# A change to a kernel

A Trainium2 kernel in Tile. Each change is traced through the code before it is run; then its result is given, and at the end why.

## The inputs

From the reference program:

~~~python
kernel_name = 'mk_adj_resnorm_d1_adj_64_67bb22'
def setup_inputs(seed: int = 0):
    np.random.seed(seed)
    _w = jnp.asarray
    def _rec_inputs():
        import jax
        import jax.numpy as jnp
        _gk = jax.random.key(seed)
        x = -0.000929 + 1 * jax.random.normal(jax.random.fold_in(_gk, 1), (8, 2048, 64), jnp.float32)
        _w = (1.0 + jnp.arange(2048, dtype=jnp.float32)) ** -0.5
        _w = _w / _w.mean()
        _pij = jnp.clip(0.00390625 * _w[:, None] * _w[None, :], 0.0, 1.0)
        _a = jax.random.uniform(jax.random.fold_in(_gk, 2), (2048, 2048)) < _pij
        adj = _a.astype(jnp.int32)
        return x, adj
    x, adj = _rec_inputs()
    def _L0_gnn_setup():
        import jax, jax.numpy as jnp
        import numpy as np
        NEG = -1e+16
        LN_EPS = 1e-05
        def _gat_layer(h, mask, b):
            scores = jnp.einsum('...nd,...md->...nm', h, h)
            scores = jnp.where(mask, scores, NEG)
            attn = jax.nn.softmax(scores, axis=-1)
            return jnp.einsum('...nm,...md->...nd', attn, h) + b
        key = jax.random.key(seed)
        ks = jax.random.split(key, 6)
        B, N, C, H, D = (8, 2048, 64, 4, 64)
        x = jax.random.normal(ks[0], (B, N, C), dtype=jnp.float32)
        graph = jax.random.randint(ks[1], (N, N), 0, 2, dtype=jnp.int32)
        bnd_h = float(np.sqrt(6.0 / (C + D)))
        Wh = jax.random.uniform(ks[2], (H, D, C), jnp.float32, -bnd_h, bnd_h)
        bh = jnp.zeros((H, D), jnp.float32)
        bnd_o = float(np.sqrt(6.0 / (H * D + D)))
        Wo = jax.random.uniform(ks[3], (D, H * D), jnp.float32, -bnd_o, bnd_o)
        bo = jnp.zeros((D,), jnp.float32)
        gamma = jnp.ones((D,), jnp.float32)
        beta = jnp.zeros((D,), jnp.float32)
        return {'x': x, 'graph': graph, 'Wh': Wh, 'bh': bh, 'Wo': Wo, 'bo': bo, 'gamma': gamma, 'beta': beta}
    _L0_gnn_all = _L0_gnn_setup()
    _L0_gnn_in = {k: v for k, v in _L0_gnn_all.items() if k in ('Wh', 'bh', 'Wo', 'bo', 'gamma', 'beta', )}
    del _L0_gnn_all
    return {
        "x": x,
        "adj": adj,
        "L0_gnn_Wh": _L0_gnn_in["Wh"],
        "L0_gnn_bh": _L0_gnn_in["bh"],
        "L0_gnn_Wo": _L0_gnn_in["Wo"],
        "L0_gnn_bo": _L0_gnn_in["bo"],
        "L0_gnn_gamma": _L0_gnn_in["gamma"],
        "L0_gnn_beta": _L0_gnn_in["beta"],
    }
~~~

## The kernel

This version passes the check below. Parts that the changes do not touch are left out, as marked.

~~~python
from contextlib import ExitStack
import math
import concourse.bass as bass
import concourse.tile as tile
from concourse import mybir
from concourse.masks import make_identity
from concourse._compat import with_exitstack
F32 = mybir.dt.float32
I32 = mybir.dt.int32
BF16 = mybir.dt.bfloat16
U8 = mybir.dt.uint8
U16 = mybir.dt.uint16
AF = mybir.ActivationFunctionType
OP = mybir.AluOpType
# ... lines 15 to 20 left out
BASE = 59
SET = 13
# ... lines 23 to 28 left out
def general_kernel(ctx: ExitStack, tc: tile.TileContext, x, adj, Wh, bh, Wo, bo, gamma, beta, out):
    nc = tc.nc
    B, N, C = x.shape
    H, D, _ = Wh.shape
    P = 128
    NB = N // P
    GI = 2
    GR = GI * P
    NG = NB // GI
    HP = H // 2
    HALF = N // 2
    const = ctx.enter_context(tc.tile_pool(name="const", bufs=1))
# ... lines 41 to 45 left out
    def slot(dtype, name):
        return epool.tile([P, N], dtype, tag="e", name=name)
# ... lines 48 to 50 left out
    def evacuate(dst, src):
        turn[0] += 1
        if turn[0] % 2:
            nc.scalar.copy(dst, src)
        else:
            nc.vector.tensor_copy(dst, src)
    ident = const.tile([P, P], F32, name="ident")
    make_identity(nc, ident)
# ... lines 59 to 72 left out
    def transpose_x(bp, st):
        xT[bp] = big.tile([P, N], F32, tag="xT", name=f"xT{bp}", bufs=2)
        for c in range(N // 512):
            p = bank(f"px{bp}_{c}")
            for k in range(4):
                nc.tensor.transpose(p[:, k * P:(k + 1) * P],
                                    st[:, 4 * c + k].rearrange("p b d -> p (b d)"), ident)
# ... lines 80 to 94 left out
    for q in range(HP):
        nc.tensor.transpose(pw[:, q * P:(q + 1) * P], wst[:, q].rearrange("p r c -> p (r c)"), ident)
        nc.tensor.transpose(pw[:, 256 + q * D:256 + (q + 1) * D], wos[:, q * P:(q + 1) * P], ident[:D, :D])
# ... lines 98 to 101 left out
    h2T = big.tile([P, N], F32, name="h2T")
# ... lines 103 to 105 left out
    def load_mask(r):
# ... lines 107 to 109 left out
        nc.vector.tensor_tensor(diag, diag, ident, OP.add)
        bias[r] = const.tile([P, N], BF16, name=f"bias{r}")
        nc.gpsimd.tensor_scalar(bias[r], st, 0.0, NEG, OP.is_le, OP.mult)
    class Unit:
# ... lines 114 to 117 left out
        def prepare(self):
# ... lines 119 to 123 left out
            n, rows = self.n, slice(self.b2 * C, (self.b2 + 1) * C)
            w = whT[rows, self.hp * P:(self.hp + 1) * P]
            xt = xT[self.bp]
            self.hT = big.tile([P, N], F32, tag="hT", name=f"hT{n}")
            for c in range(N // 512):
                p = bank(f"ph{n}_{c}")
                nc.tensor.matmul(p, w, xt[rows, c * 512:(c + 1) * 512], start=True, stop=True)
                evacuate(self.hT[:, c * 512:(c + 1) * 512], p)
            self.hN = hNs[n % 2]
            for c in range(NB // 4):
                p = bank(f"pn{n}_{c}")
                for k in range(4):
                    m = 4 * c + k
                    nc.tensor.matmul(p[:, k * P:(k + 1) * P], xt[rows, m * P:(m + 1) * P], w,
# ... lines 138 to 141 left out
        def scores(self, g, step):
            n = self.n
            i, half = divmod(step, 2)
            r = g * GI + i
            if half == 0:
# ... lines 147 to 152 left out
            for c in range(HALF // 512):
                for j in range(2):
                    rows = slice(j * D, (j + 1) * D)
                    c0 = half * HALF + c * 512
                    nc.tensor.matmul(ps[j][:, c * 512:(c + 1) * 512], self.hT[rows, r * P:(r + 1) * P],
                                     self.hT[rows, c0:c0 + 512], start=True, stop=True)
            cols = slice(half * HALF, (half + 1) * HALF)
            for j in range(2):
                e, mx = self.E[g, i, j]
                nc.vector.tensor_tensor_reduce(
                    out=e[:, cols], in0=ps[j], in1=bias[r][:, cols], scale=-1.0,
                    scalar=mx[:, 0:1] if half else FMAX, op0=OP.add, op1=OP.min,
                    accum_out=mx[:, half:half + 1])
                if half:
                    nc.scalar.activation(e, e, AF.Exp, bias=mx[:, 1:2], scale=-1.0)
        def values(self, g, between):
            n = self.n
            O = [psum.tile([P, GR], F32, tag=f"o{j}", name=f"o{n}_{g}_{j}", bufs=1) for j in range(2)]
            def turned(m):
                p = bank(f"pt{n}_{g}_{m}")
                for j in range(2):
                    for i in range(GI):
                        k = (j * GI + i) * P
                        nc.tensor.transpose(p[:, k:k + P], self.E[g, i, j][0][:, m * P:(m + 1) * P], ident)
# ... lines 177 to 179 left out
                else:
                    nc.scalar.copy(t, p)
# ... lines 182 to 196 left out
            lo, hi = slice(0, D), slice(D, 2 * D)
# ... lines 198 to 204 left out
            nc.vector.tensor_scalar(z, z, b, None, OP.add)
            nc.vector.scalar_tensor_tensor(z, z, SLOPE, z, OP.mult, OP.max)
            return lambda: self.finish(g, z) if self.second else self.project(g, z)
        def project(self, g, z):
            p = bank(f"pp{self.n}_{g}")
            w = woT[:, self.hp, :]
            rows = slice(self.b2 * D, (self.b2 + 1) * D)
# ... lines 212 to 224 left out
        def finish(self, g, z):
            n, K = self.n, 2 * GI
            p = bank(f"pf{n}_{g}")
            for i in range(GI):
                nc.tensor.transpose(p[:, i * P:(i + 1) * P], z[:, i * P:(i + 1) * P], ident)
                r = (g * GI + i) * P
                nc.tensor.transpose(p[:, GR + i * P:GR + (i + 1) * P], xT[self.bp][:, r:r + P], ident)
            rows = p.rearrange("p (s k d) -> p s k d", s=2, d=D)
            y = work.tile([P, K, D], F32, tag="y", name=f"y{n}_{g}", bufs=2)
            def norm(src, tag):
                st = small.tile([P, 4, K], F32, tag="st", name=f"st{n}_{g}_{tag}", bufs=2)
                sq = work.tile([P, K, D], F32, tag="rz", name=f"sq{n}_{g}_{tag}")
                nc.vector.tensor_reduce(st[:, 0, :], src, AX.X, OP.add)
# ... lines 238 to 240 left out
                nc.vector.tensor_reduce(st[:, 1, :], sq, AX.X, OP.add)
                nc.vector.tensor_scalar(st[:, 2, :], st[:, 1, :], 1.0 / D, EPS, OP.mult, OP.add)
# ... lines 243 to 260 left out
    todo = [(u, g) for u in units for g in range(NG)]
# ... lines 262 to 264 left out
    for k, (u, g) in enumerate(todo):
# ... lines 266 to 277 left out
        if u.second and u.bp + 1 < B // 2:
            if g == NG - 5:
                xst = load_x(u.bp + 1)
            if g == NG - 3:
# ... lines 282 to 292 left out
def fast_kernel(ctx: ExitStack, tc: tile.TileContext, x, adj, Wh, bh, Wo, bo, gamma, beta, out, flag):
    nc = tc.nc
    B, N, C = x.shape
    H, D, _ = Wh.shape
    P = 128
    NB = N // P
    Q = B // 2
    HP = H // 2
    K1 = D + 1
    PW = 2 * K1
    ROW = Q * PW
    PO = 2 * (D + 1)
    NS = (N - BASE) // SET
    NG = (NS + 1) // 2
    M = SET * H
    GM = 2 * Q * SET
# ... lines 309 to 311 left out
    NR = (NS + FIRST - 1) // FIRST
    HALFN = N // 2
    NHB = (NS + S10 - 1) // S10
    assert NS * SET == N - BASE and HUB % 4 == 0 and BASE <= HUB <= 64 and NS % S10 == 0 and (NS - ROT) % S10 == 0
    def firsts(s0, n):
        while n > 0:
            a = (s0 + ROT) % NS
            w = min(n, NS - a)
            yield s0, BASE + a, w
            s0, n = s0 + w, n - w
    def spans(p0, n):
        for a, b, shift in ((0, BASE, 0), (BASE, BASE + NS - ROT, ROT), (BASE + NS - ROT, BASE + NS, ROT - NS), (BASE + NS, N, 0)):
# ... lines 324 to 326 left out
    def set0(g):
        return min(2 * g, NS - 2)
    def quad(m):
        s0 = min(4 * m, NS - 2)
        return s0, min(4, NS - s0)
    const = ctx.enter_context(tc.tile_pool(name="const", bufs=1))
    dram = ctx.enter_context(tc.tile_pool(name="scratch", bufs=1, space=bass.MemoryType.DRAM))
    stage = ExitStack()
    early = stage.enter_context(tc.tile_pool(name="early", bufs=1))
# ... lines 336 to 342 left out
    def half(k):
        return slice(k * 64, (k + 1) * 64)
    def rows_tile(name):
        return rowp.tile([P, Q, PW], F32, tag="rows", name=name)
    def sums(p):
        return slice(p * K1, (p + 1) * K1)
    nc.scalar.preload_act_table_set("natural_log_exp_and_others")
    ident = const.tile([P, P], F32, name="ident")
    make_identity(nc, ident)
    identb = const.tile([P, P], BF16, name="identb")
    nc.vector.tensor_copy(identb, ident)
# ... lines 354 to 356 left out
    gram = early.tile([P, H, P], F32, name="gram")
# ... lines 358 to 360 left out
    bob = early.tile([P, 2, D], F32, name="bob")
    gam = const.tile([P, D], F32, name="gam")
    bet = const.tile([P, D], F32, name="bet")
    table1 = dram.tile([N, ROW], F32, name="table1")
    table2 = dram.tile([N, ROW], F32, name="table2")
    NV = (NS + 7) // 8
    rall = const.tile([P, NG + 2, 8], F32, name="rall")
    rall2 = const.tile([P, NV + 1, 8], F32, name="rall2")
    xT = early.tile([P, Q, N], F32, name="xT")
    own = const.tile([P, Q, NS * SET], F32, name="own")
    ownh = const.tile([P, 2, 2 * HUB], F32, name="ownh")
    keysi = const.tile([P, NS], I32, name="keysi")
    index = const.tile([P, NS], I32, name="index")
    mask = const.tile([P, NS, M], U8, name="mask")
# ... lines 375 to 395 left out
    in_round = [min(FIRST, NS - FIRST * r) for r in range(NR)]
# ... lines 397 to 401 left out
    for r in range(2):
        nc.sync.dma_start(out=wnat[half(r)], in_=Wh.rearrange("h d c -> d h c"))
# ... lines 404 to 410 left out
    for k in range(2):
        nc.gpsimd.dma_start(out=bob[:, k, :], in_=bo.partition_broadcast(P))
# ... lines 413 to 417 left out
    nc.gpsimd.memset(gram, 0.0)
# ... lines 419 to 421 left out
    def make_powers():
        nc.gpsimd.memset(powers, 0.0)
        d = powers[:, :3 * (32 + S10)].rearrange("p (g c) -> p g c", g=3)[:, :, :S10]
        for k in range(SET):
            nc.gpsimd.affine_select(out=d, in_=d, pattern=[[0, 3], [-1, S10]], base=-S10 * k, channel_multiplier=1,
                                    compare_op=OP.not_equal, fill=float(N << k))
# ... lines 428 to 435 left out
        for h in range(2):
# ... lines 437 to 439 left out
            for at, node, n_ in spans(BASE, NS):
                nc.vector.memset(number[64:65, h, (node - h + 1) // 2:(node + n_ - h + 1) // 2], float(at - node))
    def weights():
        pw = two("pw")
        for h in range(H):
            for r in range(2):
                w = wnat[half(r), h, :]
                nc.tensor.matmul(pw[half(r), r, h * D:(h + 1) * D], w, w, start=True, stop=True)
                nc.tensor.matmul(pw[half(r), r, (H + h) * D:(H + h + 1) * D], w, ident[half(r), half(r)],
                                 start=True, stop=True)
        for r in range(2):
            nc.vector.tensor_copy(gram[half(r), :, half(r)], pw[half(r), r, :H * D].rearrange("c (h e) -> c h e", h=H))
            nc.scalar.copy(whT[half(r), :], pw[half(r), r, H * D:])
        po = two("po")
        for hp in range(HP):
            nc.tensor.matmul(po[:, 0, hp * D:(hp + 1) * D], wos[:, hp * P:(hp + 1) * P], ident[:D, :D], start=True, stop=True)
        nc.vector.tensor_copy(woT.rearrange("p q d -> p (q d)"), po[:, 0, :HP * D])
    def turn(tp, rows):
        for q in range(Q):
            nc.tensor.transpose(tp[:, q * P:(q + 1) * P], rows[:, q, 1:1 + P], ident)
    def leaky(cat, n, name):
        z = work.tile([P, HP, 2, n], F32, tag="z", name=name, bufs=3)
        for hp in range(HP):
            nc.scalar.activation(z[:, hp], cat[:, :, hp * n:(hp + 1) * n], AF.Identity, bias=bhp[:, hp:hp + 1], scale=1.0)
# ... lines 464 to 467 left out
    def project(ot, cat, n):
        for hp in range(HP):
            for s in range(2):
                for j in range(2):
                    h = 2 * hp + j
                    nc.tensor.matmul(cat[half(j), s, hp * n:(hp + 1) * n], whT[half(s), h * D:(h + 1) * D],
                                     ot[half(s), h, :], start=True, stop=True)
    spare = own.bitcast(BF16).rearrange("p q n -> p (q n)")
    hubm = spare[:HUB, :N]
    hubs = spare[:HUB, N:N + NS * SET]
# ... lines 478 to 495 left out
    def hub_sets(b):
        return b * S10, min(S10, NS - b * S10)
    def hub_by_sets(c):
        k = slice(c * SET // 4, (c + 1) * SET // 4)
        nc.scalar.copy(hubs.rearrange("n (s k) -> n s k", k=SET)[:, :, k],
                       hubm[:, BASE:].rearrange("n (k s) -> n s k", s=NS)[:, :, k])
# ... lines 502 to 514 left out
    def hub_columns():
        py = two("pyh")
        for t in range(2):
            for h in range(H):
                nc.tensor.matmul(py[:, t, h * 2 * HUB:(h + 1) * 2 * HUB], gram[:, h, :],
# ... lines 520 to 522 left out
    def turn_x(i):
        tp = two(f"px{i}")
        turn(tp[:, 0, :], xrow[i])
        nc.scalar.copy(xT[:, :, i * P:(i + 1) * P], tp[:, 0, :].rearrange("c (q n) -> c q n", q=Q))
    def hub_scores(i, t):
        sp = two(f"sh{i}_{t}")
        for k in range(2):
            for p in range(2):
                for r in range(2):
                    nc.tensor.matmul(sp[half(r), p, k * HW:(k + 1) * HW],
                                     xT[half(p), 2 * t + k, i * P + r * 64:i * P + (r + 1) * 64],
                                     yh[half(p), t, k * HW:(k + 1) * HW], start=True, stop=True)
# ... lines 535 to 540 left out
    def hub_values(i, t):
        for v in range(2):
            for k in range(2):
                for p in range(2):
                    for u in range(2):
                        c0 = (2 * p + k) * HW + (2 * v + u) * HV
                        nc.tensor.matmul(hubo[t][half(u), v, k * PO + p * K1:k * PO + (p + 1) * K1], es[t][:, c0:c0 + 64],
                                         xrow[i][:, 2 * t + k, sums(p)], start=(i == 0 and k == 0 and p == 0),
                                         stop=(i == NB - 1), skip_group_check=True)
    def hub_end(t):
        op = hubo[t][:, :, :2 * PO].rearrange("a v (k c) -> a v k c", k=2)
        r = rall[:, NG + t, :].rearrange("a (v k p) -> a v k p", v=2, k=2)
# ... lines 553 to 558 left out
    def hub_later(t, new):
        n = 2 * HUB
        osb = hub_osb[t]
        def turn_back():
            pt = bank[0]
            for v in range(2):
                for k in range(2):
                    nc.tensor.transpose(pt[:, (2 * v + k) * P:(2 * v + k + 1) * P], osb[:, v, k, :], ident)
            ot = held["oth", t] = work.tile([P, H, n], F32, tag="ot", name=f"otbh{t}")
            nc.scalar.copy(ot.rearrange("c h (w n) -> c h w n", w=8),
                           pt.rearrange("c (w n) -> c w n", w=8)[:, :, :HV].rearrange("c w (n h) -> c h w n", h=H))
        def through_heads():
            cat = new(f"cath{t}", "C")
            project(held.pop(("oth", t)), cat, n)
            z = held["zh", t] = leaky(cat, n, f"zh{t}")
            leak(z)
        def to_table():
            z = held.pop(("zh", t))
            ph = new(f"hh{t}", "S")
            for p in range(2):
                for hp in range(HP):
                    v = z[:, hp, p, :].rearrange("d (v k m) -> d k v m", v=2, k=2)
                    nc.tensor.matmul(ph[half(p), 0, :n], woT[:, hp, :], v, start=(hp == 0), stop=(hp == HP - 1))
            nc.vector.tensor_copy(ownh[:, t, :], ph[:, 0, :n])
            nc.tensor.transpose(ph[:n, 1, :P], ownh[:, t, :], ident)
            r = rowts[t]
            nc.vector.tensor_tensor(r[:n, 1:1 + P], ph[:n, 1, :P], bob[:n].rearrange("n p d -> n (p d)"), OP.add)
            dst = table2[:BASE, :].rearrange("n (q c) -> q n c", q=Q)
# ... lines 587 to 594 left out
    byset = adj[BASE:, :].rearrange("(k s) m -> k s m", s=NS)
    def load_adj(r, t, m):
        s0 = FIRST * r + S10 * t
        ns = min(S10, NS - s0)
# ... lines 599 to 609 left out
        if m == 1:
# ... lines 611 to 613 left out
            for h in range(2):
# ... lines 615 to 622 left out
                assert c + w <= NS
                ones_at(a[:np_, h, :7 * NS].rearrange("p (k c) -> p k c", c=NS)[:, 1:, c:c + w], [[-2 * ns, 6], [-2, w]], -2 * ns - f)
                n0 = BASE + NS + s0
# ... lines 626 to 628 left out
                ones_at(a[:np_, h, c:c + 6 * NS].rearrange("p (k c) -> p k c", c=NS)[:, :, :w], [[-2 * ns, 6], [-2, w]], -ns - f)
    def powers_of(ns, g):
        return powers[:ns * SET, g * 32:(g + 1) * 32]
    def keep_keys(dst, pk):
        w = HALFN // (SEG // 2)
        nc.scalar.copy(dst.rearrange("p (j q) -> p j q", q=w), pk.rearrange("p b c -> p (b c)").rearrange("p (q j) -> p j q", q=w))
    def make_keys(r, t3, new):
# ... lines 636 to 648 left out
        part = slice(2 * t3 * 32, (2 * t3 + 2) * 32)
        keep_keys(keys[r % 2][part, :], pk[part])
    def pick(r):
# ... lines 652 to 675 left out
        def slots():
            nc.vector.tensor_copy(over[:, 2 * r + 1:2 * r + 2], best[:, P - 1:P])
            pb = two(f"pb{r}")[:, 0, :] if r == 0 else bank[0]
            nc.tensor.transpose(pb[:, :P], best, ident)
            for c, a, n in runs:
                nc.vector.tensor_copy(keysi[:, a:a + n], pb[:, c:c + n])
            t = work.tile([P, 14, SET], I32, tag="member", name=f"spare{r}").rearrange("p s k -> p (s k)")
            nc.vector.tensor_scalar(index[:, s0:s0 + n_r], keysi[:, s0:s0 + n_r], N - 1, None, OP.bitwise_and)
            nc.vector.tensor_scalar(t[:, :n_r], keysi[:, s0:s0 + n_r], float(N), float(N), OP.is_lt, OP.mult)
            nc.vector.tensor_tensor(index[:, s0:s0 + n_r], index[:, s0:s0 + n_r], t[:, :n_r], OP.add)
        slots.turns = True
        todo.append(slots)
        def members(a, b):
            def job():
                w = b - a
                t = work.tile([P, 14, SET], I32, tag="member", name=f"member{a}")
                nc.vector.tensor_tensor(t[:, :w], keysi[:, a:b].unsqueeze(2).to_broadcast([P, w, SET]),
                                        bits.unsqueeze(1).to_broadcast([P, w, SET]), OP.bitwise_and)
                nc.vector.tensor_scalar(mask[:, a:b, :].rearrange("p s (k h) -> p (s k) h", h=H),
                                        t[:, :w].rearrange("p s k -> p (s k)").unsqueeze(2).to_broadcast([P, w * SET, H]),
                                        0.0, 255.0, OP.is_equal, OP.mult)
            return job
        for a in range(s0, s0 + n_r, 14):
            todo.append(members(a, min(a + 14, s0 + n_r)))
            todo[-1].later = a >= 14
        return todo
    rows = {}
# ... lines 703 to 713 stand in the diff
        s0, w = quad(m)
        t = held["x", m] = work.tile([P, 2 * GM], F32, tag="xo", name=f"xo{m}", bufs=2)
        src = xT[:, :, BASE:].rearrange("c q (k s) -> c s q k", s=NS)[:, s0:s0 + w]
        nc.gpsimd.tensor_copy(t[:, :w * Q * SET].rearrange("c (s q k) -> c s q k", s=w, q=Q), src)
# ... lines 718 to 729 stand in the diff
        for j in range(2):
            for q in range(Q):
                for p in range(2):
                    for r in range(2):
                        nc.tensor.matmul(sp[half(r), p, (q * 2 + j) * M:(q * 2 + j + 1) * M], xt[half(p), j, q, half(r)],
                                         y[half(p), (j * Q + q) * M:(j * Q + q + 1) * M], start=True, stop=True)
    def weigh(g, sp):
        e = es[g % 2]
        nc.vector.tensor_tensor(e[:, :16 * M].rearrange("p (a q n) -> p a q n", a=2, q=Q),
                                sp[:, :, :8 * M].rearrange("p a (q n) -> p a q n", q=Q),
                                mask[:, set0(g):set0(g) + 2, :].rearrange("p s n -> p (s n)").unsqueeze(1).unsqueeze(1)
                                .to_broadcast([P, 2, Q, 2 * M]), OP.subtract)
    def lift(g):
        e = es[g % 2]
        nc.scalar.activation(e[:, :16 * M], e[:, :16 * M], AF.Exp, bias=shifts[:, 0:1], scale=1.0)
    OQ = 256
    RC = 64 + M
    def values(g, op):
        e = es[g % 2]
        rw = [rows.pop((1, 2 * g + j)) for j in range(2)]
        for q in range(Q):
            for j in range(2):
                for p in range(2):
                    c0 = (p * 8 + q * 2 + j) * M
                    o0 = q // 2 * OQ + q % 2 * (D + 2) + p
                    nc.tensor.matmul(op[half(p), j, o0:o0 + K1], e[:, c0:c0 + 64], rw[j][:, q, sums(p)], start=True, stop=True)
    def invert(g, op):
        v = op.rearrange("a j (k c) -> a (j k) c", k=2)[:, :, :2 * (D + 2)].rearrange("a w (s c) -> a w s c", s=2)
        osb = held["o", g] = work.tile([P, 4, 2, D], F32, tag="osb", name=f"osb{g}")
        r = rall[:, g, :].rearrange("a (w s) -> a w s", w=4)
        for p in range(2):
# ... lines 761 to 767 stand in the diff
            nc.tensor.transpose(turned(op)[:, w, :], osb[:RC, w].rearrange("a s c -> a (s c)"), ident[:RC, :RC])
    def keep_values(g, op):
        ot = held["ot", g] = work.tile([P, H, GM], F32, tag="ot", name=f"otb{g}")
        v = turned(op)
        for p in range(2):
            nc.scalar.copy(ot.rearrange("c h (p w n) -> c p h w n", p=2, w=4)[:, p],
                           v[:, :, p * 64:p * 64 + M].rearrange("c w (n h) -> c h w n", h=H))
    def second_maps(g, ph):
        z = held.pop(("z", g))
        for hp in range(HP):
            for p in range(2):
                src = z[:, hp, :, p * 4 * SET:(p + 1) * 4 * SET].rearrange("k s (w n) -> k s w n", w=4)
                dst = ph[half(p), :].rearrange("k (w s n) -> k s w n", w=4, s=2)
                nc.tensor.matmul(dst, woT[:, hp, :], src, start=(hp == 0), stop=(hp == HP - 1))
    def keep_own(g, ph):
        t = held["own", g] = work.tile([P, GM], F32, tag="own", name=f"own{g}")
        nc.vector.tensor_copy(t, ph)
# ... lines 785 to 796 stand in the diff
    xbs = [early.tile([P, 8, D], F32, name="xb")]
    table3 = dram.tile([NV + 1, P, 8 * D], F32, name="table3")
    def nodes(v, ap, tile):
        four = tile.rearrange("(t n) b d -> n t b d", n=32)
        for a in range(2):
            s = 8 * v + 4 * a
            w = min(4, NS - s)
            if w <= 0:
                continue
            for t in range(4):
                p0 = t * 32 + a * SET
                rest = ap[2 * (t % 2) + t // 2::4, BASE:, :].rearrange("f (k s) c -> k f s c", s=NS)[1:, :, s:s + w, :]
                yield (tile[p0 + 1:p0 + SET].rearrange("p (f w) c -> p f (w c)", f=2)[:, :, :w * D],
                       rest.rearrange("k f s c -> k f (s c)"))
            for s1, node, n in firsts(s, w):
                for t in range(2):
                    k0 = s1 - s
                    yield (four[a * SET][2 * t:2 * t + 2].rearrange("u (f w) c -> u f (w c)", f=2)[:, :, k0 * D:(k0 + n) * D],
                           ap.rearrange("(f u v) n c -> v u f (n c)", f=2, u=2)[t, :, :, node * D:(node + n) * D])
    def load_own(v):
        t = xbs[v % len(xbs)]
        if v == NV:
            for p in range(2):
                nc.sync.dma_start(out=t[p * 64:p * 64 + HUB, :Q], in_=x[p::2, :HUB, :].rearrange("q n c -> n q c"))
# ... lines 821 to 823 left out
    def add_beta(v):
        t = xbs[v % len(xbs)]
        nc.gpsimd.tensor_tensor(t, t, bet.unsqueeze(1).to_broadcast([P, 8, D]), OP.add)
        nc.sync.dma_start(out=table3[v], in_=t.rearrange("p b d -> p (b d)"))
    todo = {}
    def more(n):
        for _ in range(n):
            if pieces:
                load_adj(*pieces.pop(0))
# ... lines 833 to 844 left out
    def some(n):
        for _ in range(n):
            if picks:
                picks.pop(0)()
# ... lines 849 to 854 left out
    for i in range(NB):
# ... lines 856 to 864 left out
        if i == 9:
            nc.gpsimd.memset(rall[:, NG:, :], 1.0)
            nc.gpsimd.memset(rall2, 1.0)
            for k in range(SET):
                nc.gpsimd.memset(bits[:, k:k + 1], N << k)
# ... lines 870 to 893 left out
    for g in range(2):
        cat = two(f"cat_{g}")
        columns(g, cat)
        keep_columns(g, cat)
    hub_values(*pend)
    assert saved == NB
    rest = [job for job in picks if getattr(job, "later", False)]
    for job in picks:
        if job not in rest:
            job()
    LOOK = 5
    for g in range(LOOK - 2):
        for j in range(2):
            gather(table1, 2 * g + j, 1, rows_tile)
    for t in range(2):
        hub_end(t)
    for e in es:
        nc.vector.memset(e[:, 16 * M:16 * M + 64 - M], 1.0)
    begin.close()
    psumk = ctx.enter_context(tc.tile_pool(name="psumk", bufs=1, space=bass.MemoryType.PSUM))
    bank = [psumk.tile([P, 512], F32, name=f"bank{k}") for k in range(2)]
    begin = ExitStack()
    psum1 = begin.enter_context(tc.tile_pool(name="psum1", reuse_waits="tile", bufs=1, space=bass.MemoryType.PSUM))
    def one(name, tag):
        return psum1.tile([P, 2, 512], F32, tag=tag, name=name)
# ... lines 919 to 926 stand in the diff
    ownb = share[3][:, :Q * 2 * HUB].rearrange("c (q p n) -> c q p n", q=Q, p=2)
    linked = maskh[:, 1:10, :].rearrange("p m n -> p (m n)")[:, :NS * SET].rearrange("p (s k) -> p s k", k=SET)
    def spread_own(u):
        w = len(sets[u])
        for p in range(2):
            src = own[half(p), :, sets[u][0] * SET:(sets[u][0] + w) * SET]
            nc.scalar.copy(bd[u % 3][half(p), :w, :, 16 * p:16 * p + SET], src.rearrange("c q (k n) -> c k q n", k=w))
    def clear_own():
        nc.vector.memset(ownb, 0.0)
        for p in range(2):
            nc.vector.tensor_copy(ownb[half(p), :, p, :], ownh[half(p)].rearrange("c t (k n) -> c (t k) n", k=2))
    def clear_ends():
# ... lines 939 to 946 stand in the diff
    oh2 = bank[1]
    def hub_block(k, t):
        b = hub_order[k]
        rows["h", k] = t
        n = BASE if b == NHB else hub_sets(b)[1] * SET
        s0 = b * S10
        src = table2[:BASE, :] if b == NHB else table2[BASE:, :].rearrange("(k s) c -> s k c", s=NS)[s0:s0 + n // SET]
        nc.sync.dma_start(out=t.rearrange("n q c -> n (q c)")[:n], in_=src)
    def hub_scores2(k, sp):
        b = hub_order[k]
        n = BASE if b == NHB else hub_sets(b)[1] * SET
        held["sh", k] = sp
        for q in range(Q):
            if b == NHB:
                keys = ownh[:, q // 2, q % 2 * HUB:q % 2 * HUB + n]
            else:
                keys = own[:, q, b * S10 * SET:b * S10 * SET + n]
            nc.tensor.matmul(sp[:n, q * 2 * HUB:(q + 1) * 2 * HUB], keys, ownb[:, q, :, :].rearrange("c p n -> c (p n)"),
                             start=True, stop=True)
    def hub_lift2(k):
        b = hub_order[k]
        n = BASE if b == NHB else hub_sets(b)[1] * SET
        sp = held.pop(("sh", k))
        e = esh[k % 2]
        m = maskh[:n, 0, :].rearrange("p (k h) -> p k h", h=H)[:, :, 0] if b == NHB else maskt[:n, b, :]
        nc.vector.tensor_tensor(e[:n, :Q * 2 * HUB].rearrange("p (a n) -> p a n", a=2 * Q),
                                sp[:n, :Q * 2 * HUB].rearrange("p (a n) -> p a n", a=2 * Q),
                                m.unsqueeze(1).to_broadcast([n, 2 * Q, HUB]), OP.subtract)
        nc.scalar.activation(e[:n, :Q * 2 * HUB], e[:n, :Q * 2 * HUB], AF.Exp, bias=shifts[:n, 1:2], scale=1.0)
    def hub_values2(k):
        b = hub_order[k]
        first, last = k == 0, k == NHB
        n = BASE if b == NHB else hub_sets(b)[1] * SET
        e = esh[k % 2]
        rw = rows.pop(("h", k))
        for q in range(Q):
            for p in range(2):
                c0 = (2 * q + p) * HUB
                nc.tensor.matmul(oh2[half(p), q * W2 + p:q * W2 + p + K1], e[:n, c0:c0 + 64], rw[:n, q, sums(p)],
                                 start=(first and q == 0), stop=last, skip_group_check=True)
    def hub_step(k, sp):
        if k <= NHB:
            hub_scores2(k, sp)
            hub_lift2(k)
        if 0 < k <= NHB + 1:
            hub_values2(k - 1)
    ahead_of_second = ([clear_own] + [lambda t=t: nc.vector.memset(t, 0.0) for t in bd + es2] + [clear_ends, link] +
                       [lambda u=u: spread_own(u) for u in range(3)])
    picks = rest
    ready, done = FIRST, FIRST
    todo3 = [(1, 1, 1), (10, 2, 0), (14, 2, 1)]
    slow = hub_later(0, one) + hub_later(1, one)
    for i in range(-3, NG + 3):
        if 0 <= i + 1 < NG:
            sp = one(f"s{i + 1}", "S")
            scores(i + 1, sp)
            weigh(i + 1, sp)
        if i >= 1 and slow and len(slow) % 3:
            slow.pop(0)()
# ... lines 1006 to 1012 stand in the diff
        if 0 <= i + 2 < NG:
            t = held["T", 1, i + 2] = work.tile([P, 2, 512], F32, tag="xTg", name=f"xTg{i + 2}", bufs=3)
            for k in range(2):
                nc.scalar.copy(t[:, k, :], bank[k])
        if 0 <= i + 1 < NG:
# ... lines 1018 to 1028 stand in the diff
        if NG - LOOK <= i < NG - 1:
            for j in range(2):
                k = 2 * (i - NG + LOOK) + j
                hub_block(k, rows_tile(f"gh{k}"))
        if i + 6 < NG and i % 2 == 0 and i >= -2:
            own_rows((i + 6) // 2)
        if i >= 54 and i % 2 == 0 and ahead_of_second:
            ahead_of_second.pop(0)()
        if 0 <= (i - 30) // 2 <= NV:
            (add_beta if i % 2 else load_own)((i - 30) // 2)
        if 0 <= i - 1 < NG:
            leak(held["z", i - 1])
        if i >= 0:
            if turns():
                some(1)
            if slow and len(slow) % 3 == 0:
                slow.pop(0)()
            more(1)
            if todo3 and i == todo3[0][0]:
                r = todo3.pop(0)[1:]
                make_keys(*r, late_two)
                if r == (1, 1):
# ... lines 1051 to 1054 left out
            if not picks and not todo3 and done < NS:
                picks = pick(2)
                done = NS
            assert i + 1 + LOOK >= NG or set0(i + 1 + LOOK) + 1 < ready
        if 0 <= i - 2 < NG:
            second_maps(i - 2, ph)
        if 0 <= i - 3 < NG:
            second_rows(i - 3, pr)
        if 2 <= i + 4 < NG + NG % 2:
            columns(i + 4, cat)
        if 0 <= i - 2 < NG:
            keep_own(i - 2, ph)
        if 0 <= i - 3 < NG:
            keep_rows(i - 3, pr)
# ... lines 1069 to 1071 left out
        if 2 <= i + 4 < NG + NG % 2:
            keep_columns(i + 4, cat)
        if 0 <= i + 3 < NG:
            turn(bank[0], rows[1, 2 * (i + 3)])
        if 0 <= i < NG:
            turn_values(i, op)
            keep_values(i, op)
        if 0 <= i + 3 < NG:
            turn(bank[1], rows[1, 2 * (i + 3) + 1])
        if NG - 3 <= i < NG:
            hub_step(i - NG + 3, bank[0])
    for k in range(3, 9):
        hub_step(k, one(f"sh{k}", "OSC"[k % 3])[:, 0, :])
    assert not picks and not pieces and not todo3 and done == NS and not ahead_of_second
    begin.close()
    stage.close()
    late = ctx.enter_context(tc.tile_pool(name="late", reuse_waits="tile", bufs=2))
    psum2 = ctx.enter_context(tc.tile_pool(name="psum2", reuse_waits="tile", bufs=1, space=bass.MemoryType.PSUM))
    def bank2(name, tag, bufs=1):
        return psum2.tile([P, 2, 512], F32, tag=tag, name=name, bufs=bufs)
    xts = [late.tile([P, 2, 512], F32, name=f"xts{k}", bufs=1) for k in range(4)]
    hrows = [late.tile([P, Q, PW], F32, name=f"hrows{k}", bufs=1) for k in range(6)]
    rowt2 = [late.tile([P, Q, PW], F32, name=f"rows2_{k}", bufs=1) for k in range(RING)]
    turned_e = psum2.tile([P, 512], F32, name="turned_e", bufs=1)
# ... lines 1096 to 1102 stand in the diff
    for k in range(6):
        hub_block(8 + k, hrows[k])
    for u in range(LEAD):
        gathers(u)
    def scores2(u):
# ... lines 1108 to 1114 stand in the diff
        e = held["E", u] = late.tile([P, 4, P], F32, tag="eT", name=f"eT{u}", bufs=2)
        nc.scalar.activation(e[:, :w], sp[:, :w], AF.Exp, bias=shifts[:, 1:2], scale=1.0)
    def turn_scores(u):
        w = len(sets[u])
        e = held.pop(("E", u))
        te = turned_e.rearrange("p (k n) -> p k n", k=4)
        for k in range(w):
            nc.tensor.transpose(te[:, k, :], e[:, k, :], ident)
        held["te", u] = te
    def keep_scores(u, a):
        w = len(sets[u])
        te = held.pop(("te", u))
        on = linked[:, sets[u][0]:sets[u][0] + w, :]
        nc.vector.tensor_tensor(es2[a][:, :, :w, a * SET:(a + 1) * SET], te.rearrange("p k (b n) -> p b k n", n=16)[:, :, :w, :SET],
                                on.unsqueeze(1).to_broadcast([P, 2 * Q, w, SET]), OP.mult)
    def values2(op, sets, e, a, more):
        for k, s in enumerate(sets):
            rw = rows.pop((2, s))
            for f in range(2):
                for t in range(4):
                    q, p = 2 * f + t % 2, t // 2
                    nc.tensor.matmul(op[t * 32:(t + 1) * 32, f, k * W2 + p:k * W2 + p + K1], e[:, 2 * q + p, k, :],
                                     rw[:, q, sums(p)], start=(a == 0 and k == 0), stop=(k >= more), skip_group_check=True,
                                     tile_position=(0, t * 32))
    acts = []
    def catch_up():
        while acts:
            acts.pop(0)()
    def norm(name, i, vals, dens, nb, store):
# ... lines 1144 to 1154 left out
        def first():
            r = rall2[:, i, :nb]
            for p in range(2):
                nc.vector.reciprocal(r[half(p)] if len(dens.shape) < 4 else r[half(p)].rearrange("p (f w) -> p f w", f=2),
                                     dens[half(p), ..., p * K1])
# ... lines 1160 to 1164 left out
        def mean(k):
            def job():
                nc.vector.tensor_reduce(st[:, k, :], y, AX.X, OP.add)
            return job
        def centre(k):
# ... lines 1170 to 1172 left out
            def job():
                nc.vector.scalar_tensor_tensor(y, col(st[:, k, :]), -1.0 / D, y, OP.mult, OP.add)
                acts.append(square)
            return job
        def var(k):
            def root():
                v = roots[k]
                nc.scalar.activation(v, v, AF.Ln, bias=shifts[:, 2:3], scale=1.0 / D)
                nc.scalar.activation(v, v, AF.Exp, scale=-0.5)
            def job():
                roots[k] = late.tile([P, 8], F32, tag="var", name=f"var{k}_{name}", bufs=6)[:, :nb]
                nc.vector.tensor_reduce(roots[k], sqs.pop(k), AX.X, OP.add)
                acts.append(root)
            return job
        def scale(k):
            nc.vector.tensor_tensor(y, y, col(roots[k]), OP.mult)
        def again():
            scale(0)
            nc.vector.tensor_tensor(y, y, row(gam), OP.mult)
            nc.vector.tensor_tensor(y, y, xr[:, :nb], OP.add)
        def end():
            scale(1)
            store(y)
        return [([first], []), ([act, mean(0), centre(0)], []), ([], [var(0)]), ([], [again]),
                ([mean(1), centre(1)], []), ([], [var(1)]), ([], [end])]
    def norm_sets(v, op):
# ... lines 1199 to 1205 stand in the diff
    def norm_hub(op):
        def store(y):
            for p in range(2):
                nc.sync.dma_start(out=out[p::2, :BASE, :].rearrange("q n c -> n q c"), in_=y[p * 64:p * 64 + BASE])
        view = op[:, :4 * W2].rearrange("p (q c) -> p q c", q=Q)
        return norm("h", NV, view[:, :, 1:1 + D], view, Q, store)
    jobs = {}
    def spread(u, parts, ahead=True):
        for k, part in enumerate(parts):
            for t in range(2):
                at = jobs.setdefault((u + k, t), [])
                if k == 0 and ahead:
                    at[:0] = part[t]
                else:
                    at.extend(part[t])
    def work_on(u, t):
        for job in jobs.pop((u, t), ()):
            job()
# ... lines 1224 to 1233 stand in the diff
        nc.vector.tensor_reduce(tot[:, 2 * k:2 * k + 1], f, AX.X, OP.add)
        nc.vector.tensor_reduce(tot[:, 2 * k + 1:2 * k + 2], f, AX.X, OP.min)
        nc.vector.tensor_scalar(tot[:, 2 * k:2 * k + 1], tot[:, 2 * k:2 * k + 1], math.exp(-LOG_LOW), None, OP.is_lt)
        nc.vector.tensor_scalar(tot[:, 2 * k + 1:2 * k + 2], tot[:, 2 * k + 1:2 * k + 2], math.exp(-LOG_TOP), None, OP.is_gt)
    def lists_fit():
        nc.vector.tensor_reduce(tot[:, 4:5], over, AX.X, OP.max)
        nc.vector.tensor_scalar(tot[:, 4:5], tot[:, 4:5], float(N), None, OP.is_lt)
    def in_limits():
        nc.vector.tensor_reduce(tot[:, 5:6], tot[:, 0:5], AX.X, OP.min)
        pf = bank1("pf")
        nc.tensor.matmul(pf[0:1, 0:1], tot[:, 5:6], ones, start=True, stop=True)
        fl = late.tile([1, 1], I32, name="fl", bufs=1)
        nc.vector.tensor_scalar(fl, pf[0:1, 0:1], P - 0.5, None, OP.is_lt)
        nc.sync.dma_start(out=flag, in_=fl)
# ... lines 1248 to 1269 stand in the diff
            if k <= NHB + 1:
                hub_step(k, bank1(f"sh{k}") if k <= NHB else None)
                if 8 <= k - 1 and k + 5 <= NHB:
                    hub_block(k + 5, hrows[(k - 1 - 8) % 6])
                if k == NHB + 1:
                    spread(u + 2 - u % 2, norm_hub(oh2))
                k += 1
        if u + 3 < NU:
            turn2(u + 3, sets[u + 3][:2])
        if 0 <= u + 2 < NU:
            scores2(u + 2)
        catch_up()
        if u + 3 < NU:
            turn2(u + 3, sets[u + 3][2:])
        work_on(u, 1)
        if 3 <= u + 3 < NU:
            spread_own(u + 3)
        if u == -2:
            range_of(0, rall)
            lists_fit()
        if u == NU:
            range_of(1, rall2)
            in_limits()
    assert not jobs and not acts
# ... lines 1294 to 1324 left out
~~~

## The check

Each version is built for the chip and then run in the instruction-level simulator with its race detector on. The run must end, and the outputs must be finite and agree with the reference within bounds. A version can fail by a data race, a semaphore race, a deadlock, NaN or inf, wrong values, a read of memory that it has not written, or a refusal by the build. The simulator fills memory that was never written with NaN and refuses most reads of bytes that still belong to an earlier tile. Tile gives a tile its slot at its first write; tiles of one tag take their slots in the order in which the code first writes them, while other ready work may be reordered; a deadlock over slots is found when the kernel is built.

## Change 1, to the kernel above

~~~diff
--- before.py
+++ after.py
@@ -703,11 +703,13 @@
     held = {}
     LEAD = 9
     RING = 4 * LEAD
+    def place(s):
+        return (s + 1) % NS
     def gather(table, s, layer, new):
         t = rows[layer, s] = new(f"g{layer}_{s}")
         if layer == 1:
             s = set0(s // 2) + s % 2
-        bound = {} if layer == 2 and s < RING else dict(bounds_check=N - 1, oob_is_err=False)
+        bound = {} if layer == 2 and place(s) < RING else dict(bounds_check=N - 1, oob_is_err=False)
         nc.gpsimd.indirect_dma_start(out=t.rearrange("n q c -> n (q c)"), out_offset=None, in_=table,
                                      in_offset=bass.IndirectOffsetOnAxis(ap=index[:, s:s + 1], axis=0), **bound)
     def own_rows(m):
@@ -718,12 +720,12 @@
     def columns(g, cat):
         n = quad(g // 2)[1] * Q * SET
         for k in range(2):
-            nc.tensor.matmul(cat[:, k, 2 * GM:2 * GM + n], gram[:, g % 2 * 2 + k, :], held["x", g // 2][:, :n], start=True, stop=True)
+            nc.tensor.matmul(cat[:, k, :n], gram[:, g % 2 * 2 + k, :], held["x", g // 2][:, :n], start=True, stop=True)
     def keep_columns(g, cat):
         n = quad(g // 2)[1] * Q * SET
         if g % 2 == 0:
             held["y", g // 2] = work.tile([P, 2 * GM, H], F32, tag="yg", name=f"y{g // 2}", bufs=2)
-        nc.scalar.copy(held["y", g // 2][:, :n, g % 2 * 2:g % 2 * 2 + 2], cat[:, :, 2 * GM:2 * GM + n].rearrange("p a n -> p n a"))
+        nc.scalar.copy(held["y", g // 2][:, :n, g % 2 * 2:g % 2 * 2 + 2], cat[:, :, :n].rearrange("p a n -> p n a"))
     def scores(g, sp):
         xt = held.pop(("T", 1, g)).rearrange("c j (q n) -> c j q n", q=Q)
         y = held["y", g // 2][:, g % 2 * GM:(g % 2 + 1) * GM, :].rearrange("p n h -> p (n h)")
@@ -761,7 +763,7 @@
             nc.vector.reciprocal(r[half(p)], v[half(p), :, :, p * K1])
         nc.vector.tensor_tensor(osb, v[:, :, :, 1:K1], r.unsqueeze(3).to_broadcast([P, 4, 2, D]), OP.mult)
     def turned(op):
-        return op.rearrange("a j (k c) -> a (j k) c", k=2)[:, :, :RC]
+        return op.rearrange("a j (k c) -> a (j k) c", k=2)[:, :, 2 * (D + 2):2 * (D + 2) + RC]
     def turn_values(g, op):
         osb = held.pop(("o", g))
         for w in range(4):
@@ -785,12 +787,10 @@
         nc.gpsimd.tensor_copy(own[:, :, set0(g) * SET:(set0(g) + 2) * SET].rearrange("c q (j n) -> c j q n", j=2),
                               t.rearrange("c (j q n) -> c j q n", j=2, q=Q))
     def second_rows(g, pr):
-        t = held.pop(("own", g))
-        for p in range(2):
-            nc.tensor.transpose(pr[:, p, :], t[half(p)], ident[half(p), half(p)])
+        nc.tensor.transpose(pr, held.pop(("own", g)), ident)
     def keep_rows(g, pr):
         r = rowts[g % 4]
-        nc.vector.tensor_tensor(r[:GM, 1:1 + P].rearrange("n (p d) -> n p d", p=2), pr, bob[:GM], OP.add)
+        nc.vector.tensor_tensor(r[:GM, 1:1 + P], pr, bob[:GM].rearrange("n p d -> n (p d)"), OP.add)
         dst = table2[BASE:, :].rearrange("(n s) (q c) -> s q n c", s=NS, q=Q)
         for j in range(2):
             (nc.scalar if j and g >= NG - 2 else nc.sync).dma_start(out=dst[set0(g) + j], in_=r[j * Q * SET:(j + 1) * Q * SET])
@@ -919,8 +919,10 @@
     def late_two(name):
         return one(name, "S")
     NU = (NS + 3) // 4
-    sets = [list(range(4 * u, min(4 * u + 4, NS))) for u in range(NU)]
-    assert NU % 2 == 1
+    sets = [[NS - 1]] + [list(range(4 * u, 4 * u + 4)) for u in range(NU - 1)]
+    assert NS % 8 == 1
+    def side(u):
+        return (u - 1) % 2 if u else 0
     bd = [t.rearrange("p (k q n) -> p k q n", k=4, q=Q) for t in (share[2][:, :512], share[2][:, 512:], share[4])]
     es2 = [t.rearrange("p (b k n) -> p b k n", b=2 * Q, k=4) for t in share[:2]]
     esh = [share[5][:, k * 488:(k + 1) * 488] for k in range(2)]
@@ -939,8 +941,10 @@
         for k in range(2):
             nc.vector.memset(esh[k][:, Q * 2 * HUB:], 1.0)
         nc.vector.memset(es2[0][:, :, :, 2 * SET:], 1.0)
+        nc.vector.memset(es2[0][:, :, :1, SET:2 * SET], 1.0)
     def link():
-        nc.vector.tensor_scalar(index[:, :RING], index[:, :RING], N - 1, None, OP.bitwise_and)
+        for k in (slice(0, RING - 1), slice(NS - 1, NS)):
+            nc.vector.tensor_scalar(index[:, k], index[:, k], N - 1, None, OP.bitwise_and)
         nc.vector.tensor_scalar(linked, mask.rearrange("p s (k h) -> p s k h", h=H)[:, :, :, 0], 0.0, None, OP.is_equal)
     W2 = D + 2
     hub_order = [NHB] + list(range(NHB))
@@ -1006,7 +1010,7 @@
         cat = one(f"cat{i}", "C") if i <= NG else None
         if i > NG:
             cat = one(f"cat{i}", "S" if i == NG + 1 else "C")
-        pr = cat[:GM, :, 4 * GM:4 * GM + D]
+        ph, pr = cat[:, 0, 384:384 + GM], cat[:GM, 1, 384:512]
         if 0 <= i - 1 < NG:
             project(held.pop(("ot", i - 1)), cat, GM)
             held["z", i - 1] = leaky(cat, GM, f"z{i - 1}")
@@ -1018,11 +1022,8 @@
             lift(i + 1)
         if 0 <= i < NG:
             op = one(f"o{i}", "O")
-            ph = op[:, 0, 2 * (D + 2):2 * (D + 2) + GM]
             values(i, op)
             invert(i, op)
-        if i >= NG:
-            ph = cat[:, 0, 2 * GM:3 * GM]
         if 0 <= i + LOOK < NG and i > -3:
             for j in range(2):
                 gather(table1, 2 * (i + LOOK) + j, 1, rows_tile)
@@ -1096,7 +1097,7 @@
     def bank1(name):
         return psum2.tile([P, 512], F32, tag="T", name=name, bufs=3)
     def rows2(name):
-        return rowt2[int(name[3:]) % RING]
+        return rowt2[place(int(name[3:])) % RING]
     def gathers(u):
         for s in sets[u]:
             gather(table2, s, 2, rows2)
@@ -1108,7 +1109,7 @@
         w = len(sets[u])
         sp = bank[0].rearrange("p (k n) -> p k n", k=4)
         for k, s in enumerate(sets[u]):
-            xt = held["T", 2, s // 2].rearrange("c j (q n) -> c j q n", q=Q)
+            xt = held["T", 2, place(s + 1) // 2].rearrange("c j (q n) -> c j q n", q=Q)
             for q in range(Q):
                 nc.tensor.matmul(sp[q * 32:(q + 1) * 32, k, :], bd[u % 3][:, k, q, :], xt[:, s % 2, q, :], start=True, stop=True,
                                  tile_position=(0, q * 32))
@@ -1199,7 +1200,7 @@
         w = min(4, NS - 8 * v)
         def store(y):
             for k, (src, dst) in enumerate(nodes(v, out, y)):
-                queue = nc.sync if v < NV - 1 else (nc.sync, nc.scalar, nc.gpsimd)[k % 3]
+                queue = nc.sync if v != NV - 2 else (nc.sync, nc.scalar, nc.gpsimd)[k % 3]
                 queue.dma_start(out=dst, in_=src)
         view = op[:, :, :4 * W2].rearrange("p f (w c) -> p f w c", w=4)[:, :, :w]
         return norm(f"s{v}", v, view[:, :, :, 1:1 + D], view, 2 * w, store)
@@ -1224,10 +1225,10 @@
     def turn2(u, part):
         for s in part:
             if s % 2 == 0:
-                held["T", 2, s // 2] = xts[s // 2 % 4]
+                held["T", 2, place(s + 1) // 2] = xts[place(s + 1) // 2 % 4]
             tp = bank1(f"t2_{s}")
             turn(tp, rows[2, s])
-            nc.scalar.copy(xts[s // 2 % 4][:, s % 2, :], tp)
+            nc.scalar.copy(xts[place(s + 1) // 2 % 4][:, s % 2, :], tp)
     tot = late.tile([P, 8], F32, name="tot", bufs=1)
     def range_of(k, r):
         f = r.rearrange("p g k -> p (g k)")
@@ -1248,22 +1249,22 @@
     k = 9
     for u in range(-3, NU + 6):
         if 0 <= u < NU:
-            a = u % 2
+            a = side(u)
             if a == 0:
                 op = bank2(f"o2_{u}", "O")
-            values2(op, sets[u], es2[a], a, len(sets[u + 1]) if a == 0 and u + 1 < NU else 0)
+            values2(op, sets[u], es2[a], a, len(sets[u + 1]) if a == 0 and u else 0)
             if u + LEAD < NU:
                 gathers(u + LEAD)
-            if a == 1 or u == NU - 1:
-                parts = norm_sets(u // 2, op)
+            if u == 0:
+                nc.vector.memset(es2[0][:, :, :1, SET:2 * SET], 0.0)
+            if a == 1 or u == 0:
+                parts = norm_sets((u - 1) // 2 if u else NV - 1, op)
                 for job in parts[0][0]:
                     job()
                 spread(u + 1, parts[1:], False)
         if 0 <= u + 1 < NU:
             turn_scores(u + 1)
-            a = (u + 1) % 2
-            if u + 2 == NU:
-                nc.vector.memset(es2[a][:, :, :len(sets[u + 1]), SET:2 * SET], 1.0)
+            a = side(u + 1)
             keep_scores(u + 1, a)
         work_on(u, 0)
         for _ in range(2 if u == -3 else 1):
~~~

### Trace

1. The hunks in order.
   - `place` is added, and the `bound` test uses it.
   - `columns`/`keep_columns` move to `cat[:, :, :n]`.
   - `turned` moves to offset `2*(D+2)`.
   - `second_rows`/`keep_rows` use one 128-wide transpose.
   - `sets` is reordered with set NS-1 first, and `side` is added.
   - `clear_ends` and `link` are adapted.
   - `ph`/`pr` are both placed in `cat`.
   - `rows2`, `scores2` and `turn2` use `place`.
   - The queue choice in `norm_sets` changes.
   - The final loop uses `side`, does the norm of the odd set at u=0, and moves the memset.

2. Constants: N-BASE=1989, NS=153, NG=77, M=52, GM=104, NU=39, NV=20, LEAD=9, RING=36. `NS % 8 == 1` holds. `sets[0]=[152]`, `sets[1]=[0..3]`, `sets[38]=[148..151]`; every set appears once.

3. Does the bound exemption match `link`? `place(s) < 36` holds for s=152 and 0..34. `link` masks `index[:, 0:35]` and `index[:, 152:153]`, the same sets. Link is item 7 of `ahead_of_second`, popped at i=54+14=68. The layer-1 gather of set 152 (g=76) is issued at i=71 and so sees a masked index. The index then names a real row whose weight `mask` suppresses. Harmless.

4. PSUM in `cat`, bank by bank. `project` writes columns 0..207 of both banks, and `leaky` reads them. `second_maps` writes 384..487 of bank 0, `second_rows` writes 384..511 of bank 1, and `columns(i+4)` then writes 0..207, n=208. Can a `start` clear an open group? The Trainium skill's PSUM page says `first_mm` clears the bits of the whole bank on the written quadrants, but not the data. The `ph` groups run hp=0 for both p, then hp=1 for both p, on separate quadrants and with no other start in bank 0 between them. `columns` comes after they stop, and `keep_own` only reads data. Closed.

5. `turned`: within each 256-column half, `values` uses 0..131 (66+1+65=132 as the end), and the transposes use 132..247 (RC=116). They are disjoint and inside the half. `ph` no longer lives in `op`. Closed.

6. `second_rows`: in [128,104], out [104,128], fp32, ident 128x128, 512 bytes per partition at 384..511. Column p*64+d is the old (p, d) layout, and `bob` flattened has the same order. Closed.

7. Layer-2 rings. `rows2`: u=0..8 fill places 0..32. At u=0, place 0 is consumed, then `gathers(9)` takes sets 32..35, places 33..36, and 36%36=0. In the middle, unit u frees 4u-3..4u, and u+9 needs 4u+33..4u+36, the same slots mod 36. Closed.

8. `xts`: s=152 gives (154%153)//2=0; s=0,1 give 1; s=2,3 give 2; s=150 gives 152//2=76. For s=151, (153%153)//2=0, not 76: a wrong tile? `turn2` writes `xts[0][:, 1]`, and `scores2` reads `held["T",2,0]`, which s=152 set to `xts[0]` and nothing printed pops. 76%4=0, so both are the same tile. The odd mapping lands right.

9. `values2`: u=0 has a=0, `more`=0, so start and stop are on its only set. es2[0] columns 13..25 of k=0 are 1.0 from `clear_ends`, so the denominators are finite. They are zeroed after `values2` of u=0 and before u=1 uses them, and `keep_scores(1, 0)` comes later. u=1 starts with `more`=4, and u=2 (side 1) accumulates and stops. u=38 is side 1. Norm indices are 19 at u=0, then 0 at u=2, up to 18 at u=38. `op` is read by the `first` job before u=1 takes tag "O".

10. Norm overlap with the hub: with S10=9 (from S10*SET fitting 128 partitions; its definition is left out), NHB=17 and k=18 falls at u=5, so the hub starts at slot 6. Full-length norm tiles would number at most five at once, before as after: norms 0, 2, 4, 6 and the hub at u=6. The declarations of some tiles are left out. The last-store queue now applies to v=18, finished last. No fault is visible.

11. `bd`: who writes the own columns that `spread_own(0)` reads? The line is `src = own[half(p), :, sets[u][0] * SET:(sets[u][0] + w) * SET]`. Formerly `sets[0][0]` was 0, so columns 0..51. Now it is 152, so columns 1976..1988. The printed layer-output writer is `nc.gpsimd.tensor_copy(own[:, :, set0(g) * SET:(set0(g) + 2) * SET]...` in `keep_own(g, ph)`. Set 152 belongs only to g=76, since set0(76)=min(152,151)=151; g=75 covers sets 150 and 151.

12. When does each run? `keep_own(i - 2, ph)` reaches g=76 at i=78. `ahead_of_second` holds clear_own (i=54), five memsets (56..64), clear_ends (66), link (68), and spread_own(0), (1), (2) at i=70, 72, 74. The list is unchanged by the diff, and the later loop only has `if 3 <= u + 3 < NU: spread_own(u + 3)`, never unit 0 again. The read is therefore issued eight iterations before the write. Tile's dependencies keep the read first; they make no read-after-write edge to a write that comes later in the code.

13. What do those bytes hold at i=70? `own` is a `const` tile whose early use is `spare = own.bitcast(BF16)`: `hubm` takes bf16 columns 0..2047 and `hubs` 2048..4036, on partitions :HUB only. That is 2018.5 fp32 words. For q=0, words 1976..1988 lie in that region on the low partitions. For q=1 the flat words are 3965..3977, for q=2 5954.., for q=3 7943..; no printed line writes them before i=78, nor the upper partitions of q=0. `nc.scalar.copy(bd[0]...)` reads never-written memory, filled with NaN. A hidden initialisation would only turn it into wrong scores for set 152, since `scores2(0)` multiplies `bd[0]` with the gathered rows.

14. Units 1 and 2 read sets 0..3 and 4..7, long written. The later `spread_own(3..)` run in the second phase, after `keep_own(76)`. Only unit 0 is hit.

15. Weighing: the PSUM moves, rings, flags and norm order close. The read of `own` columns 1976..1988 at i=70, before their write at i=78, is certain on every schedule. It should show first as a read of unwritten memory; NaN on the way, or wrong values if hidden lines fill those bytes, are the alternatives.

Verdict before the run: it reads memory that it has not written, or goes out of bounds (chance of passing: 4 in 100).

### Result

The version read memory that it had not written, or went out of bounds.

~~~text
RuntimeError: Attempt to read data for sbuf tensor own_103 (id: 24) accessed memory that's partially uninitialized
~~~

## Trying a fix

Steps 11 to 13 found this fault. The message's `own_103` is the tile `own`: `spread_own(0)` reads its columns 1976..1988 at i=70, while `keep_own` first fills them at i=78. The repair must issue that one spread after the first-layer loop and before `scores2(0)`; units 1 and 2 may stay.

~~~diff
--- before.py
+++ after.py
@@ -996,5 +996,5 @@
             hub_values2(k - 1)
     ahead_of_second = ([clear_own] + [lambda t=t: nc.vector.memset(t, 0.0) for t in bd + es2] + [clear_ends, link] +
-                       [lambda u=u: spread_own(u) for u in range(3)])
+                       [lambda u=u: spread_own(u) for u in range(1, 3)])
     picks = rest
     ready, done = FIRST, FIRST
@@ -1082,4 +1082,5 @@
         if NG - 3 <= i < NG:
             hub_step(i - NG + 3, bank[0])
+    spread_own(0)
     for k in range(3, 9):
         hub_step(k, one(f"sh{k}", "OSC"[k % 3])[:, 0, :])
~~~

After the loop `keep_own(76)` has been issued, so Tile orders the copy behind its write, and `scores2(0)` comes later still. `bd[0]` was zeroed at i=56, and `spread_own(3)` follows at u=0. The queue of early jobs shrinks to ten, so it is empty by i=72 and its assertion holds; `link` keeps its place. No space is added. What remains is a second fault in the new order of norms or in left-out tile counts, which the early read may have hidden. Chance of passing: 85 in 100.

The patched version passed the check.

The run confirms that issuing `spread_own(0)` after the first loop cures the fault; the patched version was not run on a chip. Tile now has an earlier write to order the copy behind, and no wait beyond that is added. The patch gives up only this copy's early place among the first-layer iterations. The spread need not wait for the end of the first-layer loop, as the text before the run had it: any place in the code after the call of `keep_own(76)` at i=78 and before `scores2(0)` would serve. Directly before the loop `for u in range(-3, NU + 6):` is one such place, since `scores2(0)` comes at u=-2.

## Why change 1 failed

The deciding rule, write before read, comes from the code and the message: Tile orders conflicting accesses as the code writes them. Before the change `spread_own(0)` read columns 0..51, which `keep_own(0)` and `keep_own(1)` had stored at i=2 and 3. A chip (not run) would be harmed: by code order it would put leftover bytes into set 152's scores.

The trace in hindsight. The forecast was right, and by the real cause. Steps 11 and 12 decided it, and step 13 accounts for the word "partially": 4037 bf16 columns cover 2018.5 words, so by the printed lines only q=0 on the hub partitions had been touched.

Step 10 leaned on left-out lines for `S10` and the norm tiles, and step 9 for what the `first` job reads. The result settles step 13's doubt about a hidden initialisation of `own`: none covers all the bytes read. The pass of the patched version leaves no sign of a fault in the PSUM moves, rings and norm order, which it keeps.

To carry over. When a change reorders the units that a later phase consumes, take each job hoisted ahead of that phase, recompute the columns it now reads, and see that the code writes them before it, in an earlier trip or earlier in the same one.
